# A change to a kernel

A Trainium2 kernel in Tile for eight cores. Each change is traced through the code before it is run; then its result is given, and at the end why.

## The inputs

From the reference program:

~~~python
kernel_name = 'mk_flamingo_gated_d1_seqx_r4_610644'
~~~

The reference program's inputs, by name, type and shape, before any split over the cores:

~~~text
x: bfloat16 [1, 2048, 256]
ctx_1024: bfloat16 [1, 1601, 256]
g_xattn: bfloat16 [1]
g_ffn: bfloat16 [1]
L0_xattn_Wq: bfloat16 [256, 32]
L0_xattn_bq: bfloat16 [32]
L0_xattn_Wk: bfloat16 [256, 32]
L0_xattn_bk: bfloat16 [32]
L0_xattn_Wv: bfloat16 [256, 32]
L0_xattn_bv: bfloat16 [32]
L0_xattn_Wo: bfloat16 [32, 256]
L0_xattn_bo: bfloat16 [256]
L0_ffn_router_w: bfloat16 [256, 8]
L0_ffn_router_b: bfloat16 [8]
L0_ffn_w1: bfloat16 [8, 256, 1024]
L0_ffn_b1: bfloat16 [8, 1024]
L0_ffn_w2: bfloat16 [8, 1024, 256]
L0_ffn_b2: bfloat16 [8, 256]
~~~

## The kernel

This version passes the check below.

~~~python
import concourse.bass as bass
import concourse.tile as tile
from concourse import mybir
from concourse.dve_ops import TENSOR_ADD_SAT
from concourse.masks import make_identity
from concourse.kernels.custom_comms.mesh import tile_mesh_allgather_device, tile_mesh_alltoall_device
F32 = mybir.dt.float32
BF16 = mybir.dt.bfloat16
ACTF = mybir.ActivationFunctionType
ALU = mybir.AluOpType
AX = mybir.AxisListType
ENG = mybir.EngineType
S = 2048
SK = 1601
D = 256
NT = 13
E = 8
DFF = 1024
TOPK = 512
SCALE = 1.0 / (32.0 ** 0.5)
GROUPS = [list(range(8))]
NPASS = 6
SUM_LO, SUM_HI = 1e-20, 1e20
LOCAL = 577
KW = [128, 128, 128, 128, 128, 65]
KWJ = [128, 128, 128, 128, 65] + [128] * 8
def input_shard_spec():
    return {"x": (None, ("core_a", "core_b", "hbm"), None)}
def kernel(tc, ins, outs):
    nc = tc.nc
    out = outs[0]
    ins = {k: v[:] for k, v in ins.items()}
    x = ins["x"][0]
    ctx = ins["ctx_1024"][0]
    with tc.sbuf_pool(name="const", bufs=1) as cp, \
            tc.sbuf_pool(name="work", bufs=2) as wp, \
            tc.manual_schedule(engines={ENG.PE, ENG.Activation, ENG.DVE, ENG.SP, ENG.Pool}):
        body(tc, nc, ins, out, x, ctx, cp, wp)
def body(tc, nc, ins, out, x, ctx, cp, wp):
    with tc.psum_pool(name="ps_h", bufs=2) as ps_h, \
            tc.psum_pool(name="ps_o", bufs=1) as ps_o, \
            tc.psum_pool(name="ps_m", bufs=1) as ps_m:
        x_sb = cp.tile([128, 2, D], BF16, name="x_sb")
        c_sb = cp.tile([128, 6, D], BF16, name="c_sb")
        wqkv = cp.tile([128, 3, 2, 32], BF16, name="wqkv")
        brow = cp.tile([1, 2, 32], BF16, name="brow")
        bvb = cp.tile([128, 32], BF16, name="bvb")
        wo = cp.tile([33, D], BF16, name="wo")
        gl = cp.tile([128, 2], BF16, name="gl")
        wr_b = cp.tile([128, 2, E], BF16, name="wr_b")
        rb_b = cp.tile([128, E], BF16, name="rb_b")
        b1n = cp.tile([64, 128], BF16, name="b1n")
        b2 = cp.tile([E, D], BF16, name="b2")
        warm = cp.tile([128, 1], F32, name="warm")
        dummy = cp.tile([128, 512], BF16, name="dummy")
        idb = cp.tile([128, 128], BF16, name="idb")
        mask = cp.tile([128, 8, 128], BF16, name="mask")
        def make_mask(name, off):
            m8 = cp.tile([128, 8], BF16, name=name)
            nc.gpsimd.memset(m8[:], 1.0)
            pat = [[-32, 2], [-4, 4]]
            v = m8[:].rearrange("p (a b) -> p a b", a=2)
            nc.gpsimd.affine_select(out=v, in_=v, pattern=pat, compare_op=ALU.is_ge, fill=0.0, base=-1 - off, channel_multiplier=1)
            pat = [[32, 2], [4, 4]]
            nc.gpsimd.affine_select(out=v, in_=v, pattern=pat, compare_op=ALU.is_ge, fill=0.0, base=4 + off, channel_multiplier=-1)
            return m8
        make_identity(nc, idb[:])
        m8 = make_mask("m8", 0)
        nc.gpsimd.dma_start(out=brow[:, 0], in_=ins["L0_xattn_bq"].unsqueeze(0))
        nc.gpsimd.dma_start(out=brow[:, 1], in_=ins["L0_xattn_bk"].unsqueeze(0))
        nc.vector.memset(warm[:], 0.0)
        nc.vector.memset(dummy[:], 0.0)
        wqa = cp.tile([128, 2, 2, 4, 32], BF16, name="wqa")
        nc.vector.memset(wqa[:], 0.0)
        rows = cp.tile([1, 2, 4, 32], BF16, name="rows")
        nc.vector.memset(rows[:], 0.0)
        nc.vector.memset(rows[:, 1, :, 0:1], 1.0)
        qpad = cp.tile([128, 4, 32], BF16, name="qpad")
        nc.vector.memset(qpad[:], 0.0)
        ones = cp.tile([128, 128], BF16, name="ones")
        nc.vector.memset(ones[:], 1.0)
        vas = [cp.tile([128, n, 8, 5], BF16, name=f"va{i}") for i, n in enumerate((4, 1))]
        for v in vas:
            nc.vector.memset(v[:], 1.0)
        kvo = cp.tile([128, 168], BF16, name="kvo")
        nc.vector.memset(kvo[:, 128:168], 1.0)
        kvg = cp.tile([128, 8, 168], BF16, name="kvg")
        ev = cp.tile([128, 8, 2], F32, name="ev")
        tha = cp.tile([128, 8, 2], F32, name="tha")
        ya = cp.tile([128, 8, D], BF16, name="ya")
        yc = cp.tile([128, 8, D], BF16, name="yc")
        opened = tc.collective(replica_groups=GROUPS, shared_outs=[kvg[:], ev[:], tha[:], ya[:], yc[:]], sems=6)
        cc = opened.__enter__()
        def gather(i, dst, src, pattern):
            cc.remote_dma_broadcast_einops(dst, src, remote_sem=cc.sems[i], repeat=pattern)
            cc.wait_inc(cc.sems[i], 16, acquire=[dst])
        nc.scalar.dma_start(out=wqkv[:, 0], in_=ins["L0_xattn_Wq"].rearrange("(k p) c -> p k c", p=128))
        nc.scalar.dma_start(out=wqkv[:, 1], in_=ins["L0_xattn_Wk"].rearrange("(k p) c -> p k c", p=128))
        nc.scalar.activation(warm[:], warm[:], ACTF.Exp)
        nc.sync.dma_start(out=x_sb[:, 0], in_=x[0:128])
        nc.sync.dma_start(out=c_sb[:, 0:2], in_=ctx[0:256].rearrange("(t p) d -> p t d", p=128))
        nc.sync.dma_start(out=c_sb[:, 2:4], in_=ctx[256:512].rearrange("(t p) d -> p t d", p=128))
        nc.scalar.dma_start(out=wqkv[:, 2], in_=ins["L0_xattn_Wv"].rearrange("(k p) c -> p k c", p=128))
        nc.scalar.dma_start(out=bvb[:], in_=ins["L0_xattn_bv"].partition_broadcast(128))
        pid = nc.sync.partition_id()
        nc.sync.dma_start(out=c_sb[:, 4], in_=ctx[bass.ds(pid * 128 + LOCAL, 128)])
        nc.sync.dma_start(out=c_sb[0:65, 5], in_=ctx[512:LOCAL])
        nc.sync.dma_start(out=x_sb[:, 1], in_=x[128:256])
        w1 = [cp.tile([128, 2, DFF], BF16, name=f"w1_{e}") for e in range(E)]
        w2 = [cp.tile([128, 8, D], BF16, name=f"w2_{e}") for e in range(E)]
        def load_w1(e):
            nc.sync.dma_start(out=w1[e][:], in_=ins["L0_ffn_w1"][e].rearrange("(k p) f -> p k f", p=128))
        nc.sync.dma_start(out=b1n[:], in_=ins["L0_ffn_b1"].rearrange("e (f p) -> (e f) p", p=128))
        nc.sync.dma_start(out=wo[0:32], in_=ins["L0_xattn_Wo"])
        nc.sync.dma_start(out=wo[32:33], in_=ins["L0_xattn_bo"].unsqueeze(0))
        nc.sync.dma_start(out=gl[:, 0:1], in_=ins["g_xattn"].partition_broadcast(128))
        nc.sync.dma_start(out=gl[:, 1:2], in_=ins["g_ffn"].partition_broadcast(128))
        nc.sync.dma_start(out=wr_b[:], in_=ins["L0_ffn_router_w"].rearrange("(k p) e -> p k e", p=128))
        nc.sync.dma_start(out=rb_b[:], in_=ins["L0_ffn_router_b"].partition_broadcast(128))
        nc.sync.dma_start(out=b2[:], in_=ins["L0_ffn_b2"])
        def load_weights():
            for e in range(E):
                load_w1(e)
            for e in range(E):
                nc.sync.dma_start(out=w2[e][:], in_=ins["L0_ffn_w2"][e].rearrange("(f p) d -> p f d", p=128))
        nc.vector.tensor_copy(mask[:], m8[:].unsqueeze(2).to_broadcast([128, 8, 128]))
        mhalf = cp.tile([128, 1], F32, name="mhalf")
        nc.gpsimd.memset(mhalf[:], -0.5)
        idf = cp.tile([128, 128], F32, name="idf")
        dsel = cp.tile([128, 16], BF16, name="dsel")
        dth = cp.tile([128, 16], F32, name="dth")
        thm = cp.tile([128, 1], F32, name="thm")
        dc = cp.tile([128, NPASS], F32, name="dc")
        thr = cp.tile([128, NPASS + 1], F32, name="thr")
        io16 = cp.tile([128, 16], F32, name="io16")
        mean_w = cp.tile([128, 128], BF16, name="mean_w")
        ots = [cp.tile([33, 128], BF16, name=f"ot{t}") for t in range(2)]
        def late_constants():
            make_identity(nc, idf[:])
            nc.gpsimd.iota(io16[:], [[1, 16]], base=1, channel_multiplier=0, allow_small_or_imprecise_dtypes=True)
            nc.gpsimd.memset(mean_w[:], 1.0 / D)
            for t in range(2):
                nc.gpsimd.memset(ots[t][32:33], 1.0)
        def search_constants():
            with nc.allow_low_precision("0 and 1"):
                nc.vector.tensor_reduce(dsel[:], idb[:].rearrange("p (r n) -> p n r", n=16), AX.X, ALU.add)
            nc.vector.tensor_tensor(dth[:], dsel[:], io16[:], ALU.mult)
            nc.vector.tensor_reduce(thm[:], dth[:], AX.X, ALU.add)
            for i in range(NPASS):
                d = (17.0 ** -(i + 2) if i + 1 < NPASS else 0.0) - 17.0 ** -(i + 1)
                nc.vector.tensor_scalar(dc[:, i:i + 1], thm[:], d, None, ALU.mult)
            nc.vector.tensor_scalar(thr[:, 0:1], thm[:], 1.0 / 17.0, None, ALU.mult)
        def stats(src, between=None):
            st = wp.tile([128, 6], F32, name="st", tag="st")
            mv = wp.tile([128, 2], F32, name="mv", tag="mv")
            nc.vector.bn_stats(st[:], src)
            nc.vector.bn_aggr(mv[:], st[:])
            if between is not None:
                between()
            rs = wp.tile([128, 1], F32, name="rs", tag="rs")
            ve = wp.tile([128, 1], F32, name="ve", tag="ve")
            nc.vector.tensor_scalar(ve[:], mv[:, 1:2], 1e-5, None, ALU.add)
            nc.gpsimd.tensor_tensor(rs[:], ve[:], mhalf[:], ALU.pow)
            return mv, rs
        cols = cp.tile([128, 2], F32, name="cols")
        xnt = cp.tile([128, 2, 2, 128], BF16, name="xnt")
        qbd = [cp.tile([128, 8, 128], BF16, name=f"qbd{t}") for t in range(2)]
        def qnorm(t):
            mv, rs = stats(x_sb[:, t])
            xn = wp.tile([128, D], BF16, name="xn", tag="xn")
            nc.vector.tensor_scalar(xn[:], x_sb[:, t], mv[:, 0:1], rs[:, 0:1], ALU.subtract, ALU.mult)
            return xn
        def qtr(t, xn):
            pxt = ps_m.tile([128, 2, 128], BF16, name="pxt", tag="m")
            for k in range(2):
                nc.tensor.transpose(pxt[:, k], xn[:, k * 128:(k + 1) * 128], idb[:])
            nc.vector.tensor_copy(xnt[:, t], pxt[:])
        def qproj(t):
            pq = ps_m.tile([128, 128], F32, name="pq", tag="m")
            for k in range(2):
                nc.tensor.matmul(pq[:], lhsT=wqa[:, 0, k].rearrange("p g r -> p (g r)"), rhs=xnt[:, t, k], start=k == 0, stop=k == 1)
            qt = wp.tile([128, 128], BF16, name="qt", tag="qt")
            nc.vector.tensor_scalar(qt[:], pq[:], cols[:, 0:1], None, ALU.add)
            qheads(t, qt)
        def qheads(t, qt):
            for a in range(2):
                hs = slice(4 * a, 4 * a + 4)
                nc.vector.tensor_tensor(qbd[t][:, hs], qt[:].unsqueeze(1).to_broadcast([128, 4, 128]), mask[:, hs], ALU.mult)
            if t == 1:
                m2 = make_mask("m2", 64)
                nc.gpsimd.tensor_tensor(m2[:], m2[:], m8[:], ALU.add)
                nc.gpsimd.tensor_tensor(qrow[:], qt[:].unsqueeze(1).to_broadcast([128, 8, 128]), m2[:].unsqueeze(2).to_broadcast([128, 8, 128]), ALU.mult)
        qrow = cp.tile([128, 8, 128], BF16, name="qrow")
        ct = [cp.tile([128, 6, 128], BF16, name=f"ct{k}") for k in range(2)]
        kts = [cp.tile([128, n], BF16, name=f"kt{i}") for i, n in enumerate((256, 256, 65))]
        ctf = [c[:].rearrange("p t q -> p (t q)") for c in ct]
        def kv_tr(js, act=False, pair=None):
            n = len(js)
            w = sum(KW[j] for j in js)
            o = js[0] * 128
            ptrs = [ps_h.tile([128, n * 128], BF16, name="ptr", tag="h") if pair is None else pair[:, k] for k in range(2)]
            for k in range(2):
                for i, j in enumerate(js):
                    nc.tensor.transpose(ptrs[k][:, i * 128:i * 128 + KW[j]], c_sb[0:KW[j], j, k * 128:(k + 1) * 128], idb[0:KW[j], 0:KW[j]])
            for k in range(2):
                ptr = ptrs[k]
                if act and k == 1:
                    nc.scalar.copy(ctf[1][:, o:o + w], ptr[:, 0:w])
                else:
                    nc.vector.tensor_copy(ctf[k][:, o:o + w], ptr[:, 0:w])
        def kv_k(pool, tag, js, dst, act=False):
            w = sum(KW[j] for j in js)
            o = js[0] * 128
            pk = pool.tile([128, w], F32, name="pk", tag=tag)
            for k in range(2):
                nc.tensor.matmul(pk[:], lhsT=wqa[:, 1, k].rearrange("p g r -> p (g r)"), rhs=ctf[k][:, o:o + w], start=k == 0, stop=k == 1)
            if act:
                nc.scalar.activation(dst, pk[:], ACTF.Identity, bias=cols[:, 1:2])
                yield
            c = 0
            for d in dst:
                n = d.shape[-1]
                nc.vector.tensor_scalar(d, pk[:, c:c + n], cols[:, 1:2], None, ALU.add)
                c += n
                yield
        def kv_v(pool, tag, js, dst):
            n = len(js)
            w = KW[js[0]]
            pv = pool.tile([128, n, 32], F32, name="pv", tag=tag)
            for i, j in enumerate(js):
                for k in range(2):
                    nc.tensor.matmul(pv[0:w, i], lhsT=ct[k][:, j, 0:w], rhs=wqkv[:, 2, k], start=k == 0, stop=k == 1)
            nc.vector.tensor_tensor(
                dst, pv[0:w, 0:n].rearrange("p t (h d) -> p t h d", h=8),
                bvb[0:w].rearrange("p (h d) -> p h d", h=8).unsqueeze(1).to_broadcast([w, n, 8, 4]), ALU.add)
        def ktile(j):
            return kts[j // 2][:, j % 2 * 128:j % 2 * 128 + KWJ[j]] if j < 5 else kvg[:, j - 5, 0:128]
        def vtile(j, h):
            return vas[j // 4][0:KWJ[j], j % 4, h] if j < 5 else kvg[:, j - 5, 128 + 5 * h:133 + 5 * h]
        x1 = cp.tile([128, 2, D], F32, name="x1")
        p_all = cp.tile([128, 2, E], F32, name="p_all")
        xtb = cp.tile([128, 2, 2, 128], BF16, name="xtb")
        tg = cp.tile([128, 2], F32, name="tg")
        wr = cp.tile([128, 2, E], F32, name="wr")
        rb = cp.tile([128, E], F32, name="rb")
        b1c = cp.tile([128, 64], F32, name="b1c")
        def scores(ps_s, t, j, mid=None):
            w = KWJ[j]
            s = ps_s.tile([128, 2, 512], F32, name="s", tag="s")
            for half in range(2):
                if half and mid is not None:
                    next(mid)
                nc.tensor.matmul(s[0:w, half], lhsT=ktile(j),
                                 rhs=qbd[t][:, 4 * half:4 * half + 4].rearrange("p h q -> p (h q)"), start=True, stop=True)
            return expo(s, w)
        def expo(s, w):
            ex = wp.tile([128, 8, 128], BF16, name="ex", tag="ex", bufs=4)
            nc.scalar.activation(ex[0:w].rearrange("p h q -> p (h q)"), s[0:w].rearrange("p a b -> p (a b)"), ACTF.Exp, scale=SCALE)
            return ex
        def scores_pair(ps_s, js):
            ss = [ps_s.tile([128, 2, 512], F32, name="s", tag="s") for _ in js]
            for i, j in enumerate(js):
                for half in range(2):
                    g = 64 * i + 32 * half
                    nc.tensor.matmul(ss[i][:, half], lhsT=ktile(j)[g:g + 32],
                                     rhs=qrow[g:g + 32, 4 * half:4 * half + 4].rearrange("p h q -> p (h q)"), start=True, stop=True)
            return [expo(s, 128) for s in ss]
        def av(o, ex, j, first, last):
            w = KWJ[j]
            for h in range(8):
                nc.tensor.matmul(o[:, h], lhsT=ex[0:w, h], rhs=vtile(j, h), start=first and h == 0,
                                 stop=last and h == 7, skip_group_check=True)
        okc = cp.tile([128, 2], F32, name="okc")
        oks = cp.tile([128, 2, 8], F32, name="oks")
        okb = cp.tile([128, 1], BF16, name="okb")
        flag = cp.tile([1, 1], mybir.dt.int32, name="flag")
        def okay_sums(t, o):
            nc.vector.tensor_scalar(oks[:, t], sums[:, t], SUM_LO, None, ALU.is_ge)
            nc.vector.scalar_tensor_tensor(oks[:, t], sums[:, t], SUM_HI, oks[:, t], ALU.is_le, ALU.mult, accum_out=okc[:, t:t + 1])
        def true_max(t):
            negm = wp.tile([128, 8], F32, name="negm", tag="negm")
            part = wp.tile([128, 4], F32, name="part", tag="part")
            for h in range(8):
                for c, keys in enumerate((kts[0][:], kts[1][:], kts[2][:], kvg[:, 0:4, 0:128], kvg[:, 4:8, 0:128])):
                    pm = ps_h.tile([128, 512], F32, name="pm", tag="h")
                    w = keys.free_size()
                    nc.tensor.matmul(pm[:, 0:w], lhsT=qbd[t][:, h], rhs=keys, start=True, stop=True)
                    d = negm[:, h:h + 1] if c == 0 else part[:, c - 1:c]
                    nc.vector.tensor_reduce(d, pm[:, 0:w], AX.X, ALU.max)
                for c in range(4):
                    nc.vector.tensor_tensor(negm[:, h:h + 1], negm[:, h:h + 1], part[:, c:c + 1], ALU.max)
            nc.vector.tensor_scalar(negm[:], negm[:], -1.0, None, ALU.mult)
            hilo = wp.tile([128, 8, 33], BF16, name="hilo", tag="hilo")
            nc.vector.memset(hilo[:], 0.0)
            nc.vector.tensor_copy(hilo[:, :, 0], negm[:])
            nc.vector.tensor_tensor(hilo[:, :, 32], negm[:], hilo[:, :, 0], ALU.subtract)
            for a in range(2):
                pr = ps_m.tile([33, 4, 128], F32, name="pr", tag="m")
                for i in range(4):
                    nc.tensor.matmul(pr[:, i], lhsT=hilo[:, 4 * a + i], rhs=idb[:], start=True, stop=True)
                d = qbd[t][0:33, 4 * a:4 * a + 4]
                nc.vector.tensor_tensor(d, d, pr[:], ALU.add)
        sums = cp.tile([128, 2, 8], F32, name="sums")
        mine = cp.tile([128, 2], F32, name="mine")
        def post(t, o):
            r = wp.tile([128, 8], F32, name="r", tag="r")
            nc.vector.tensor_copy(sums[:, t], o[:, :, 4])
            nc.vector.reciprocal(r[:], sums[:, t])
            on = wp.tile([128, 8, 4], BF16, name="on", tag="on")
            nc.vector.tensor_tensor(on[:], o[:, :, 0:4], r[:].unsqueeze(2).to_broadcast([128, 8, 4]), ALU.mult)
            yield
            pt = ps_m.tile([32, 128], BF16, name="pt", tag="m")
            nc.tensor.transpose(pt[:], on[:].rearrange("p h d -> p (h d)"), idb[:])
            nc.vector.tensor_copy(ots[t][0:32], pt[:])
            yield
            pp = ps_m.tile([128, D], F32, name="pp", tag="m")
            nc.tensor.matmul(pp[:], lhsT=ots[t][:], rhs=wo[:], start=True, stop=True)
            nc.vector.scalar_tensor_tensor(x1[:, t], pp[:], tg[:, 0:1], x_sb[:, t], ALU.mult, ALU.add)
            mv, rs = stats(x1[:, t])
            yield
            px = ps_m.tile([128, 2, 128], F32, name="px", tag="m")
            for k in range(2):
                nc.tensor.transpose(px[:, k], x1[:, t, k * 128:(k + 1) * 128], idf[:])
            xtf = wp.tile([128, 2, 128], F32, name="xtf", tag="xtf")
            nc.vector.tensor_copy(xtf[:], px[:])
            xb = wp.tile([128, D], BF16, name="xb", tag="xb")
            nc.vector.tensor_scalar(xb[:], x1[:, t], mv[:, 0:1], rs[:, 0:1], ALU.subtract, ALU.mult)
            yield
            pl = ps_m.tile([128, E], F32, name="pl", tag="m")
            for k in range(2):
                nc.tensor.matmul(pl[:], lhsT=xtf[:, k], rhs=wr[:, k], start=k == 0, stop=k == 1)
            if t == 0:
                yield
            pxb = ps_o.tile([128, 2, 128], BF16, name="pxb", tag="o") if t == 1 else ps_h.tile([128, 2, 128], BF16, name="pxb", tag="h")
            for k in range(2):
                nc.tensor.transpose(pxb[:, k], xb[:, k * 128:(k + 1) * 128], idb[:])
            if t == 0:
                nc.vector.tensor_copy(xtb[:, t], pxb[:])
                yield
            lg = wp.tile([128, E], F32, name="lg", tag="lg")
            nc.vector.scalar_tensor_tensor(lg[:], pl[:], rs[:, 0:1], rb[:], ALU.mult, ALU.add)
            nm = wp.tile([128, 1], F32, name="nm", tag="nm")
            nc.vector.tensor_reduce(nm[:], lg[:], AX.X, ALU.max, negate=True)
            ss = wp.tile([128, 1], F32, name="ss", tag="ss")
            nc.scalar.activation(lg[:], lg[:], ACTF.Exp, bias=nm[:], accum_out=ss[:])
            if t == 1:
                nc.vector.tensor_copy(xtb[:, t], pxb[:])
            rr = wp.tile([128, 1], F32, name="rr", tag="rr")
            nc.vector.reciprocal(rr[:], ss[:])
            nc.vector.tensor_scalar(p_all[:, t], lg[:], rr[:], None, ALU.mult)
        h1 = {}
        todo1 = [(t, g) for t in range(2) for g in range(16)]
        cnt = [0]
        def bank(name):
            cnt[0] += 1
            if ps_y is None:
                return (ps_m if cnt[0] % 3 == 0 else ps_h).tile([128, 512], F32, name=name, tag="m" if cnt[0] % 3 == 0 else "h")
            if cnt[0] % 2:
                return ps_h.tile([128, 512], F32, name=name, tag="h")
            return ps_y.tile([128, 512], F32, name=name, tag="y")
        ps_y = None
        def mm1(eng, hbank=False, ph=None):
            if not todo1:
                return
            t, g = todo1.pop(0)
            e, fq = divmod(g, 2)
            if fq == 0:
                h1[t, e] = cp.tile([128, 8, 128], BF16, name=f"h1_{t}_{e}")
            if ph is None:
                ph = ps_h.tile([128, 512], F32, name="ph", tag="h") if hbank else bank("ph")
            mm1_group(t, g, eng, ph)
        def mm1_group(t, g, eng, ph):
            e, fq = divmod(g, 2)
            ht = h1[t, e]
            ph = ph[:].rearrange("p (a b) -> p a b", a=4)
            for i in range(4):
                f = fq * 4 + i
                for k in range(2):
                    nc.tensor.matmul(ph[:, i], lhsT=w1[e][:, k, f * 128:(f + 1) * 128], rhs=xtb[:, t, k], start=k == 0, stop=k == 1)
            b = b1c[:, g * 4:g * 4 + 4]
            if eng[0] == "v":
                nc.vector.custom_op(TENSOR_ADD_SAT, out=ht[:, fq * 4:fq * 4 + 4], in0=ph,
                                    in1=b[:].unsqueeze(2).to_broadcast([128, 4, 128]), s0=float("inf"), s1=0.0)
            else:
                for i in range(4):
                    nc.scalar.activation(ht[:, fq * 4 + i], ph[:, i], ACTF.Relu, bias=b[:, i:i + 1])
        def wcopy(i, copy=nc.vector.tensor_copy):
            for k in range(2):
                copy(wqa[:, i, k, :, 1:17].rearrange("p (a h) c -> p a h c", a=2),
                                      wqkv[:, i, k].rearrange("p (h c) -> p h c", h=2).unsqueeze(1).to_broadcast([128, 2, 2, 16]))
        def brows(i):
            nc.vector.tensor_copy(rows[:, i, :, 1:17].rearrange("o (a h) c -> o a h c", a=2), brow[:, i].rearrange("o (h c) -> o h c", h=2).unsqueeze(1).to_broadcast([1, 2, 2, 16]))
        with tc.psum_pool(name="ps_s", bufs=2) as ps_s:
            pd = ps_m.tile([128, 512], F32, name="pd", tag="m")
            def spin(p, n, w=512):
                for i in range(n):
                    nc.tensor.matmul(p[:, 0:w], lhsT=dummy[:, 0:128], rhs=dummy[:, 0:w], start=True, stop=True)
            spin(pd, 4)
            pxr = ps_s.tile([128, 2, 128], BF16, name="pxr", tag="s")
            for k in range(2):
                nc.tensor.transpose(pxr[:, k], x_sb[:, 0, k * 128:(k + 1) * 128], idb[:])
            xrt = cp.tile([128, 2, 128], BF16, name="xrt")
            mv, rs = stats(x_sb[:, 0], lambda: nc.vector.tensor_copy(xrt[:], pxr[:]))
            spin(pd, 1)
            pw = ps_o.tile([128, 32], F32, name="pw", tag="o")
            for k in range(2):
                nc.tensor.matmul(pw[:], lhsT=ones[:], rhs=wqkv[:, 0, k], start=k == 0, stop=k == 1)
            csb = cp.tile([128, 32], F32, name="csb")
            nc.scalar.copy(csb[:], pw[:])
            pqn = ps_m.tile([128, 32], F32, name="pqn", tag="m")
            for k in range(2):
                nc.tensor.matmul(pqn[:], lhsT=xrt[:, k], rhs=wqkv[:, 0, k], start=k == 0, stop=k == 1)
            brows(0)
            qu = cp.tile([128, 32], F32, name="qu")
            nc.vector.scalar_tensor_tensor(qu[:], csb[:], mv[:, 0:1], pqn[:], ALU.mult, ALU.subtract)
            wcopy(1, nc.scalar.copy)
            nc.vector.tensor_scalar(qpad[:, 0:2, 1:17], qu[:].rearrange("p (h c) -> p h c", h=2), rs[:, 0:1], None, ALU.mult)
            brows(1)
            kv_tr([0, 1], act=True)
            pcol = ps_o.tile([128, 2], F32, name="pcol", tag="o")
            def bcol(c):
                nc.tensor.matmul(pcol[:, c:c + 1], lhsT=rows[:, c].rearrange("o g r -> o (g r)"), rhs=ones[0:1, 0:1], start=True, stop=True)
                return lambda: nc.vector.tensor_copy(cols[:, c:c + 1], pcol[:, c:c + 1])
            bcol(0)()
            pd2 = ps_s.tile([128, 512], F32, name="pd2", tag="s")
            spin(pd2, 1, 320)
            pq = ps_m.tile([128, 128], BF16, name="pq", tag="m")
            nc.tensor.transpose(pq[:], qpad[:].rearrange("p g r -> p (g r)"), idb[:])
            qt = wp.tile([128, 128], BF16, name="qt", tag="qt")
            nc.vector.tensor_scalar(qt[:], pq[:], -1.0, cols[:, 0:1], ALU.mult, ALU.add)
            def k0(j):
                pk = ps_s.tile([128, 128], F32, name="pk", tag="s")
                for k in range(2):
                    nc.tensor.matmul(pk[:], lhsT=wqa[:, 1, k].rearrange("p g r -> p (g r)"), rhs=ct[k][:, j], start=k == 0, stop=k == 1)
                return lambda: nc.scalar.activation(kts[0][:, j * 128:(j + 1) * 128], pk[:], ACTF.Identity, bias=cols[:, 1:2])
            bcol(1)()
            ka = k0(0)
            kb = k0(1)
            qheads(0, qt)
            ka()
            kb()
            kv_tr([2, 3], act=True)
            seq = [(0, j) for j in range(NT)] + [(1, j) for j in (4, 0, 1, 2, 3, 5, 6, 7, 8, 9, 10, 11, 12)]
            sh = [ps_m.tile([128, 512], F32, name="sa", tag="m"), ps_s.tile([128, 512], F32, name="sb", tag="s")]
            ex0 = wp.tile([128, 8, 128], BF16, name="ex", tag="ex", bufs=4)
            for a in range(2):
                nc.tensor.matmul(sh[a][:], lhsT=ktile(0), rhs=qbd[0][:, 4 * a:4 * a + 4].rearrange("p h q -> p (h q)"), start=True, stop=True)
                nc.scalar.activation(ex0[:, 4 * a:4 * a + 4].rearrange("p h q -> p (h q)"), sh[a][:], ACTF.Exp, scale=SCALE)
            pto = ps_o.tile([128, 2, 256], BF16, name="pto", tag="o")
            kv_tr([4, 5], pair=pto)
            next(kv_k(ps_h, "h", [2, 3], [kts[1][:]]))
            exs = {0: ex0, 1: scores(ps_s, 0, 1)}
            k45 = kv_k(ps_h, "h", [4, 5], [kvo[:, 0:128], kts[2][:]])
            next(k45)
            exs[2] = scores(ps_s, 0, 2)
            kv_v(ps_o, "o", [4], kvo[:, 128:168].rearrange("p (t h d) -> p t h d", t=1, h=8)[:, :, :, 0:4])
            gather(0, kvg[:], kvo[:], "R p f -> S p R f")
            nc.vector.memset(w1[0][:, 0, 0:1], 0.0)
            load_weights()
            kv_v(ps_m, "m", [0, 1, 2, 3], vas[0][:, :, :, 0:4])
            next(k45)
            wcopy(0)
            late_constants()
            o = {}
            gen = None
            for n, (t, j) in enumerate(seq):
                first, last = n % NT == 0, n % NT == NT - 1
                if first:
                    o[t] = ps_o.tile([128, 8, 5], F32, name="o", tag="o")
                if n == 12:
                    av(o[t], exs.pop(n), j, first, last)
                    gen = post(0, o[0])
                    next(gen)
                if n == 0:
                    exs[3] = scores(ps_s, *seq[3])
                if 1 < n <= 16 or n == 23:
                    exs[n + 2] = scores(ps_s, *seq[n + 2], mid=gen if 13 <= n <= 16 else None)
                if n in (18, 20, 22):
                    exs[n + 1], exs[n + 2] = scores_pair(ps_s, [seq[n + 1][1], seq[n + 2][1]])
                if n <= 16 and n != 12 or n == 25:
                    av(o[t], exs.pop(n), j, first, last)
                if n in (18, 20, 22, 24):
                    for i in (n - 1, n):
                        av(o[t], exs.pop(i), seq[i][1], False, False)
                if n == 2:
                    kv_v(ps_m, "m", [5], vas[1][0:65, :, :, 0:4])
                    xn1 = qnorm(1)
                if n == 5:
                    qtr(1, xn1)
                if n == 6:
                    qproj(1)
                if n == 7:
                    nc.vector.tensor_copy(wr[:], wr_b[:])
                    nc.vector.tensor_copy(rb[:], rb_b[:])
                    search_constants()
                if n == 8:
                    pcs = ps_m.tile([128, E], F32, name="pcs", tag="m")
                    for k in range(2):
                        nc.tensor.matmul(pcs[:], lhsT=mean_w[:], rhs=wr_b[:, k], start=k == 0, stop=k == 1)
                    nc.vector.tensor_tensor(wr[:], wr[:], pcs[:].unsqueeze(1).to_broadcast([128, 2, E]), ALU.subtract)
                if n == 10:
                    pb1 = ps_m.tile([128, 64], BF16, name="pb1", tag="m")
                    nc.tensor.transpose(pb1[:], b1n[:], idb[0:64, 0:64])
                    nc.vector.tensor_copy(b1c[:], pb1[:])
                if n == 10:
                    nc.scalar.activation(tg[:], gl[:], ACTF.Tanh)
                if n in (12, 18):
                    next(gen, None)
                if n == 16:
                    okay_sums(0, o[0])
                if n == 25:
                    gen = post(1, o[1])
                    next(gen)
                if n >= 16:
                    mm1("v")
                if n in (18, 20, 22):
                    mm1("v")
        def spread(ev):
            evr = wp.tile([128, 2, 8, 16], F32, name="evr", tag="evr", bufs=1)
            nc.vector.tensor_copy(evr[:], ev[:].rearrange("p r t -> p t r").unsqueeze(3).to_broadcast([128, 2, 8, 16]))
            pvl = ps_m.tile([128, 2, 128], F32, name="pvl", tag="m")
            for t in range(2):
                nc.tensor.matmul(pvl[:, t], lhsT=evr[:, t].rearrange("p r n -> p (r n)"), rhs=idf[:], start=True, stop=True)
            return pvl
        def count(pvl, i):
            cm = wp.tile([128, 256], BF16, name="cm", tag="cm")
            cn = wp.tile([128, 1], BF16, name="cn", tag="cn")
            with nc.allow_low_precision("counts up to 256 are exact in bf16"):
                nc.vector.tensor_scalar(cm[:], pvl[:].rearrange("p a b -> p (a b)"), thr[:, i:i + 1], None, ALU.is_ge, ALU.add, accum_out=cn[:])
            u = wp.tile([128, 1], F32, name="u", tag="u")
            nc.vector.tensor_tensor(u[:], thr[:, i:i + 1], dc[:, i:i + 1], ALU.add)
            return cn, u
        def narrow(pc, cn, u, i):
            nc.tensor.matmul(pc[:], lhsT=cn[:].to_broadcast([128, 128]), rhs=dsel[:], start=True, stop=True)
            ok = wp.tile([128, 16], F32, name="ok", tag="ok")
            nk = wp.tile([128, 1], F32, name="nk", tag="nk")
            nc.vector.tensor_scalar(ok[:], pc[:], float(TOPK) - 0.5, None, ALU.is_ge, ALU.add, accum_out=nk[:])
            nxt = thr[:, i + 1:i + 2] if i < NPASS - 1 else mine[:, 0:1]
            nc.vector.scalar_tensor_tensor(nxt, nk[:], 17.0 ** -(i + 1), u[:], ALU.mult, ALU.add)
        gtb = cp.tile([128, 2, E], BF16, name="gtb")
        gtt = cp.tile([E, 2, 128], BF16, name="gtt")
        okm = cp.tile([1, 1], F32, name="okm")
        def gate_values(tha):
            nc.vector.tensor_tensor(gt[:], p_all[:], tha[:, :, 0:1].rearrange("p a b -> p (b a)").unsqueeze(1).to_broadcast([128, 2, E]), ALU.is_ge)
            nc.vector.scalar_tensor_tensor(gt[:], gt[:], tg[:, 1:2], p_all[:], ALU.mult, ALU.mult)
            nc.vector.tensor_copy(gtb[:], gt[:])
        def gate_rows(copy):
            pg = ps_m.tile([E, 2, 128], BF16, name="pg", tag="m")
            for t in range(2):
                nc.tensor.transpose(pg[:, t], gtb[:, t], idb[:])
            copy(gtt[:], pg[:])
        gt = cp.tile([128, 2, E], F32, name="gt")
        y = cp.tile([128, 2, D], BF16, name="y")
        ov = out[0].rearrange("(r t p) d -> t p r d", p=128, t=2)
        def redo():
            for t in range(2):
                true_max(t)
                o2 = ps_o.tile([128, 8, 5], F32, name="o2", tag="o")
                for j in range(NT):
                    w = KWJ[j]
                    ex = wp.tile([128, 8, 128], BF16, name="ex", tag="ex", bufs=4)
                    for a in range(2):
                        sh = ps_h.tile([128, 512], F32, name="sh", tag="h")
                        nc.tensor.matmul(sh[0:w], lhsT=ktile(j), rhs=qbd[t][:, 4 * a:4 * a + 4].rearrange("p h q -> p (h q)"), start=True, stop=True)
                        nc.scalar.activation(ex[0:w, 4 * a:4 * a + 4].rearrange("p h q -> p (h q)"), sh[0:w], ACTF.Exp, scale=SCALE)
                    av(o2, ex, j, j == 0, j == NT - 1)
                for _ in post(t, o2):
                    pass
            for t in range(2):
                for g in range(16):
                    mm1_group(t, g, "a", ps_h.tile([128, 512], F32, name="ph", tag="h"))
            ev2 = cp.tile([128, 8, 2], F32, name="ev2")
            tile_mesh_alltoall_device(tc, ev2[:], p_all[:], "R p t S -> S p R t", replica_groups=GROUPS)
            pvl = spread(ev2)
            for i in range(NPASS):
                cn, u = count(pvl, i)
                narrow(ps_o.tile([128, 16], F32, name="pc", tag="o"), cn, u, i)
            tha2 = cp.tile([128, 8, 2], F32, name="tha2")
            tile_mesh_allgather_device(tc, tha2[:], mine[:], "R p f -> S p R f", replica_groups=GROUPS)
            gate_values(tha2)
            gate_rows(nc.vector.tensor_copy)
            pb = ps_m.tile([128, 2, D], F32, name="pb", tag="m")
            for t in range(2):
                nc.tensor.matmul(pb[:, t], lhsT=gtt[:, t], rhs=b2[:], start=True, stop=True)
            nc.vector.tensor_tensor(x1[:], x1[:], pb[:], ALU.add)
            for t in range(2):
                for e in range(E):
                    py = ps_h.tile([128, 512], F32, name="py", tag="h")
                    for f in range(8):
                        nc.tensor.matmul(py[:, 0:D], lhsT=h1[t, e][:, f], rhs=w2[e][:, f], start=f == 0, stop=f == 7)
                    dst = y[:, t] if e == E - 1 else x1[:, t]
                    nc.vector.scalar_tensor_tensor(dst, py[:, 0:D], gt[:, t, e:e + 1], x1[:, t], ALU.mult, ALU.add)
                yr = cp.tile([128, 8, D], BF16, name=f"yr{t}")
                tile_mesh_allgather_device(tc, yr[:], y[:, t], "R p d -> S p R d", replica_groups=GROUPS)
                nc.sync.dma_start(out=ov[t], in_=yr[:])
        with tc.psum_pool(name="ps_y", bufs=4, reuse_waits="tile") as ps_y:
            def mm2(t, e):
                py = (ps_y.tile([128, 512], F32, name="py", tag="y") if t == 0 or e >= 4 else ps_h.tile([128, 512], F32, name="py", tag="h"))[:].rearrange("p (a b) -> p a b", a=2)
                pys.append(py)
                for i in range(2):
                    for f in range(8):
                        nc.tensor.matmul(py[:, i], lhsT=h1[t, e + i][:, f], rhs=w2[e + i][:, f], start=f == 0, stop=f == 7)
                        if f % 4 == 3:
                            yield
            def mm2h(c):
                for e0, ne in ((0, 4), (4, 4)) if c == 0 else ((0, 2), (2, 2), (4, 1), (5, 1), (6, 1), (7, 1)):
                    py = (ps_h.tile([128, 512], F32, name="py", tag="h") if c == 1 and e0 < 4 else ps_y.tile([128, 512], F32, name="py", tag="y"))[:].rearrange("p (a b) -> p a b", a=4)
                    for i in range(ne):
                        e = e0 + i
                        pyb[c, e] = py[:, i]
                        for f in range(8):
                            nc.tensor.matmul(py[:, i], lhsT=h1[1, e][:, f], rhs=w2[e][:, f, c * 128:(c + 1) * 128], start=f == 0, stop=f == 7)
                    yield
            yb = [cp.tile([128, 128], BF16, name=f"yb{c}") for c in range(2)]
            def quanta():
                for e in (0, 2, 4, 6):
                    yield from mm2(0, e)
            work2 = quanta()
            turn = [0]
            def fill():
                turn[0] ^= 1
                if turn[0] and len(todo1) > 16:
                    mm1("a", hbank=True)
                else:
                    next(work2, None)
            pyb = {}
            STT = nc.vector.scalar_tensor_tensor
            acc = cp.tile([128, 2, D], F32, name="acc")
            def gates(t, cs, get, dst):
                def g(e):
                    return gt[:, t, e:e + 1]
                xx, aa = x1[:, t, cs], acc[:, t, cs]
                nc.vector.tensor_scalar(aa, get(1), g(1), None, ALU.mult)
                STT(xx, get(0), g(0), xx, ALU.mult, ALU.add)
                STT(aa, get(3), g(3), aa, ALU.mult, ALU.add)
                STT(xx, get(2), g(2), xx, ALU.mult, ALU.add)
                STT(xx, get(4), g(4), xx, ALU.mult, ALU.add)
                STT(aa, get(5), g(5), aa, ALU.mult, ALU.add)
                yield
                nc.vector.tensor_tensor(xx, xx, aa, ALU.add)
                STT(xx, get(6), g(6), xx, ALU.mult, ALU.add)
                STT(dst, get(7), g(7), xx, ALU.mult, ALU.add)
            pys = []
            for k in range(5):
                if k:
                    next(gen, None)
                if k == 3:
                    okay_sums(1, o[1])
                    nc.vector.tensor_tensor(okb[:], okc[:, 0:1], okc[:, 1:2], ALU.add)
                for _ in range((2, 1, 1, 2, 2)[k]):
                    fill()
            cc.remote_dma_broadcast_einops(ev[:], p_all[:], remote_sem=cc.sems[1], rearrange="R p t S -> S p R t")
            cc.wait_inc(cc.sems[1], 16, acquire=[ev[:]])
            pf = ps_m.tile([128, 1], F32, name="pf", tag="m")
            nc.tensor.matmul(pf[:], lhsT=ones[:], rhs=okb[:], start=True, stop=True)
            nc.vector.tensor_copy(mine[:, 1:2], pf[:])
            while len(todo1) > 16:
                mm1("a", hbank=True)
            mm1("a")
            mm1("v")
            mm1("a")
            fill()
            pvl = spread(ev)
            for i in range(NPASS):
                cn, u = count(pvl, i)
                pc = ps_o.tile([128, 16], F32, name="pc", tag="o")
                mm1("a", hbank=True)
                fill()
                narrow(pc, cn, u, i)
            gather(2, tha[:], mine[:], "R p f -> S p R f")
            for eng in "av":
                mm1(eng, hbank=True)
                fill()
            gate_values(tha)
            mm1("a", hbank=True)
            fill()
            gate_rows(nc.scalar.copy)
            ga = gates(0, slice(0, D), lambda e: pys[e // 2][:, e % 2], y[:, 0])
            mm1("a", hbank=True)
            fill()
            next(ga)
            for eng, b in ("v", ps_y), ("a", ps_y), ("v", ps_h):
                mm1(eng, ph=b.tile([128, 512], F32, name="ph", tag="h" if b is ps_h else "y"))
                fill()
            assert not todo1
            for _ in work2:
                pass
            pb = ps_m.tile([128, 2, D], F32, name="pb", tag="m")
            for t in range(2):
                nc.tensor.matmul(pb[:, t], lhsT=gtt[:, t], rhs=b2[:], start=True, stop=True)
            nc.vector.tensor_tensor(x1[:], x1[:], pb[:], ALU.add)
            next(ga, None)
            nc.vector.tensor_reduce(okm[:], tha[0:1, :, 1], AX.X, ALU.min)
            nc.vector.tensor_copy(flag[:], okm[:])
            gather(3, ya[:], y[:, 0], "R p d -> S p R d")
            nc.sync.dma_start(out=ov[0], in_=ya[:])
            for c in range(2):
                for _ in mm2h(c):
                    pass
                for _ in gates(1, slice(c * 128, (c + 1) * 128), lambda e: pyb[c, e], yb[c][:]):
                    pass
                gather(4 + c, yc[:, :, c * 128:(c + 1) * 128], yb[c][:], "R p d -> S p R d")
            opened.__exit__(None, None, None)
            okay = nc.values_load(flag[:], min_val=0, max_val=2048)
            nc.sync.dma_start(out=ov[1], in_=yc[:])
            with tc.If(okay != 2048, preferred_fallthrough_block=False):
                redo()
~~~

## The check

Each version is built for the chip and then run in the instruction-level simulator with its race detector on. The run must end, and the outputs must be finite and agree with the reference within bounds. A version can fail by a data race, a semaphore race, a deadlock, NaN or inf, wrong values, a read of memory that it has not written, or a refusal by the build. The simulator fills memory that was never written with NaN and refuses most reads of bytes that still belong to an earlier tile. Tile gives a tile its slot at its first write; tiles of one tag take their slots in the order in which the code first writes them, while other ready work may be reordered; a deadlock over slots is found when the kernel is built. The race detector takes semaphore waits and drains, with what follows from them, as order. Queue order serves between TensorE's matmuls and transposes, except in the row-tile case below; on another engine it does not order a compute instruction's write after an earlier compute instruction's read, whatever the distance. It also counts as data races, when nothing orders them, two engines on one PSUM bank and 32-partition quadrant, reads included; two matmuls from different row tiles of one tiling mode into one bank and quadrant; and two Pool instructions in which different Q7 cores both read or both write the same 16 partitions, the cores being counted from each operand's start partition. A wait on an engine's compute instruction covers its earlier compute instructions. Most reads of SBUF or PSUM bytes last written under another tensor's name are refused, padding included.

## Change 1, to the kernel above

~~~diff
--- before.py
+++ after.py
@@ -72,9 +72,9 @@
         nc.vector.memset(dummy[:], 0.0)
         wqa = cp.tile([128, 2, 2, 4, 32], BF16, name="wqa")
         nc.vector.memset(wqa[:], 0.0)
-        rows = cp.tile([1, 2, 4, 32], BF16, name="rows")
+        rows = cp.tile([128, 2, 4, 32], BF16, name="rows")
         nc.vector.memset(rows[:], 0.0)
-        nc.vector.memset(rows[:, 1, :, 0:1], 1.0)
+        nc.vector.memset(rows[0:1, 1, :, 0:1], 1.0)
         qpad = cp.tile([128, 4, 32], BF16, name="qpad")
         nc.vector.memset(qpad[:], 0.0)
         ones = cp.tile([128, 128], BF16, name="ones")
@@ -389,7 +389,7 @@
                 copy(wqa[:, i, k, :, 1:17].rearrange("p (a h) c -> p a h c", a=2),
                                       wqkv[:, i, k].rearrange("p (h c) -> p h c", h=2).unsqueeze(1).to_broadcast([128, 2, 2, 16]))
         def brows(i):
-            nc.vector.tensor_copy(rows[:, i, :, 1:17].rearrange("o (a h) c -> o a h c", a=2), brow[:, i].rearrange("o (h c) -> o h c", h=2).unsqueeze(1).to_broadcast([1, 2, 2, 16]))
+            nc.vector.tensor_copy(rows[0:1, i, :, 1:17].rearrange("o (a h) c -> o a h c", a=2), brow[:, i].rearrange("o (h c) -> o h c", h=2).unsqueeze(1).to_broadcast([1, 2, 2, 16]))
         with tc.psum_pool(name="ps_s", bufs=2) as ps_s:
             pd = ps_m.tile([128, 512], F32, name="pd", tag="m")
             def spin(p, n, w=512):
@@ -419,7 +419,7 @@
             kv_tr([0, 1], act=True)
             pcol = ps_o.tile([128, 2], F32, name="pcol", tag="o")
             def bcol(c):
-                nc.tensor.matmul(pcol[:, c:c + 1], lhsT=rows[:, c].rearrange("o g r -> o (g r)"), rhs=ones[0:1, 0:1], start=True, stop=True)
+                nc.tensor.matmul(pcol[:, c:c + 1], lhsT=rows[:, c].rearrange("o g r -> o (g r)"), rhs=ones[:, 0:1], start=True, stop=True)
                 return lambda: nc.vector.tensor_copy(cols[:, c:c + 1], pcol[:, c:c + 1])
             bcol(0)()
             pd2 = ps_s.tile([128, 512], F32, name="pd2", tag="s")
@@ -473,15 +473,17 @@
                     next(gen)
                 if n == 0:
                     exs[3] = scores(ps_s, *seq[3])
-                if 1 < n <= 16 or n == 23:
-                    exs[n + 2] = scores(ps_s, *seq[n + 2], mid=gen if 13 <= n <= 16 else None)
-                if n in (18, 20, 22):
+                if 1 < n <= 15:
+                    exs[n + 2] = scores(ps_s, *seq[n + 2], mid=gen if n >= 13 else None)
+                if n == 16:
+                    next(gen)
+                if n in (17, 19, 21, 23):
                     exs[n + 1], exs[n + 2] = scores_pair(ps_s, [seq[n + 1][1], seq[n + 2][1]])
-                if n <= 16 and n != 12 or n == 25:
+                if n <= 17 and n != 12:
                     av(o[t], exs.pop(n), j, first, last)
-                if n in (18, 20, 22, 24):
+                if n in (19, 21, 23, 25):
                     for i in (n - 1, n):
-                        av(o[t], exs.pop(i), seq[i][1], False, False)
+                        av(o[t], exs.pop(i), seq[i][1], False, i == 25)
                 if n == 2:
                     kv_v(ps_m, "m", [5], vas[1][0:65, :, :, 0:4])
                     xn1 = qnorm(1)
@@ -504,7 +506,7 @@
                     nc.vector.tensor_copy(b1c[:], pb1[:])
                 if n == 10:
                     nc.scalar.activation(tg[:], gl[:], ACTF.Tanh)
-                if n in (12, 18):
+                if n in (12, 17):
                     next(gen, None)
                 if n == 16:
                     okay_sums(0, o[0])
@@ -513,14 +515,14 @@
                     next(gen)
                 if n >= 16:
                     mm1("v")
-                if n in (18, 20, 22):
+                if n in (17, 19, 21):
                     mm1("v")
         def spread(ev):
             evr = wp.tile([128, 2, 8, 16], F32, name="evr", tag="evr", bufs=1)
             nc.vector.tensor_copy(evr[:], ev[:].rearrange("p r t -> p t r").unsqueeze(3).to_broadcast([128, 2, 8, 16]))
             pvl = ps_m.tile([128, 2, 128], F32, name="pvl", tag="m")
             for t in range(2):
-                nc.tensor.matmul(pvl[:, t], lhsT=evr[:, t].rearrange("p r n -> p (r n)"), rhs=idf[:], start=True, stop=True)
+                nc.tensor.transpose(pvl[:, t], evr[:, t].rearrange("p r n -> p (r n)"), idf[:])
             return pvl
         def count(pvl, i):
             cm = wp.tile([128, 256], BF16, name="cm", tag="cm")
~~~

### Trace

1. The diff, in order.
 - `rows` goes from `[1, 2, 4, 32]` to `[128, 2, 4, 32]`; the memset of ones is cut to `rows[0:1, 1, :, 0:1]`.
 - `brows` writes `rows[0:1, i, :, 1:17]`.
 - `bcol` contracts over 128 partitions with `ones[:, 0:1]`, into `pcol` (ps_o, tag "o").
 - The loop over `seq` moves single scores to n = 2..15, a bare `next(gen)` to n = 16, pairs to n = 17, 19, 21, 23, and `av` calls to match (tags "s", "ex", "o").
 - The draining `next(gen, None)` moves from 18 to 17, the extra `mm1("v")` from 18, 20, 22 to 17, 19, 21 (tags "h", "m").
 - `spread` uses `nc.tensor.transpose` into `pvl` (ps_m) where a matmul with the identity stood.

2. `rows`: are partitions 1..127 written before PE reads them? `nc.vector.memset(rows[:], 0.0)` now covers all 128 partitions under that name. Partition 0 then gets ones at column 0 of c = 1 and the bias from `brow[:, i]`, both on partition 0. `ones` is memset whole to 1.0. The product for output row m is rows[0, c, m] * 1 plus 127 terms 0 * 1, so the old value. Operands: lhsT [128, 128] bf16, rhs [128, 1] bf16, output [128, 1] fp32 in one bank; legal. The language already reserves a one-partition tile's bytes on every partition, so space does not grow.

3. Does `bcol(1)` disturb column 0 of `pcol`? `start=True` clears written-bits over the bank, not data, as the Trainium skill's PSUM page states, and `bcol(0)()` has issued its copy of column 0 first. Bank sharing between that DVE read and the next PE write is a dependency that Tile tracks within one tile. Going from 1 row to 128 makes the matmul a full-height one, so no new row tile appears.

4. Is each `exs` entry made once and consumed once? `seq` has 26 entries.
 - Made before the loop: 0, 1, 2. n = 0: 3. n = 2..15: 4..17. n = 17: 18, 19. n = 19: 20, 21. n = 21: 22, 23. n = 23: 24, 25.
 - Consumed: n = 0..17 each their own (12 in its own branch); n = 19: 18, 19; n = 21: 20, 21; n = 23: 22, 23; n = 25: 24, 25.
 Nothing is missing or popped twice.

5. Do the accumulation flags hold? `first` is true at n = 13, which goes through `n <= 17 and n != 12`. The stop comes at `i == 25`, h = 7. `post(1, o[1])` is created at n = 25 after that `av`, so `o[1]` is complete in program order when `sums` copies it.

6. Can the four "ex" slots deadlock? At n = 17, 17 is live when 18 and 19 are written: three slots. At n = 19: 18, 19, 20, 21 are live, four; 20 and 21 take slots of 16 and 17, whose `av` calls were issued at n = 16 and 17, ahead on PE. At n = 23: 22..25, with 20 and 21 consumed at n = 21. The limit is met and not passed, and no `av` that must free a slot stands behind the score that needs it.

7. "s" has two slots of two banks. The pair at n = 17 follows the scores for 16 and 17, whose Exp calls were issued at n = 14 and 15. The pair's four row tiles g = 0, 32, 64, 96 write `ss[i][:, half]`, four different banks, so different row tiles do not share a bank. Between n = 17 and n = 19 the reuse goes through the Exp reads. The last users before ps_y are now a pair; each of its tiles has an Exp reader on which the release depends.

8. Are the new pair members valid? Order t = 1 gives n = 18 → j 5, 19 → 6, ..., 24 → 11, 25 → 12. All are j ≥ 5, so `ktile(j)` is `kvg[:, j - 5, 0:128]` with 128 keys, and `expo(s, 128)` matches. j = 5 and j = 12 formerly went through full `scores`, and the others change between i = 0 and i = 1: does the upper half carry the same heads? `wcopy` broadcasts over a = 2, so groups 2 and 3 repeat groups 0 and 1; `brows` repeats the bias alike. `qrow` uses `m2 + m8`, with `m2` made at offset 64, so rows 64..127 hold the same masked queries. Row 0 of a group has ones in the keys, but the mask starts at `base=-1 - off`, which zeroes that query row. Either position gives the same scores. `qrow` is written in `qproj(1)` at n = 6, well before n = 17.

9. Does bare `next(gen)` at n = 16 raise StopIteration? For t = 0 `post` yields six times: after `on`, `ots`, stats, `xb`, `pl`, `xtb`. Calls: n = 12 twice (yields 1, 2), n = 13, 14, 15 inside `scores` (3, 4, 5), n = 16 (6), n = 17 runs to the end, guarded by None. The bare call lands on the sixth yield. It also issues the `xtb[:, 0]` copy before the first `mm1("v")` at n = 16, as that matmul needs.

10. `pl` holds the only "m" slot from n = 15 until `lg` reads it at n = 17. Could `mm1` ask for "m" in between? `bank` takes ps_m when `cnt % 3 == 0`: n = 16 is count 1, n = 17 counts 2 and 3, and the third comes after `next(gen, None)` has issued the `lg` read. So no cycle. Later: n = 19 counts 5, 6; n = 21 counts 8, 9; n = 24 is 12; n = 25 is 13, and the next user, `pt`, follows. Total 13, as before, so the later `todo1` arithmetic (3 more for t = 0, then 16) is unchanged.

11. PE and DVE around n = 16: PE transposes into `pxb`, DVE copies it, PE runs `av(16)`, then `mm1` waits for the copy. On DVE the copy stands ahead of `okay_sums` and the `mm1` evacuation. No wait points backwards. `okay_sums(0)` reads `sums[:, 0]` written at n = 12.

12. `spread`: evr is fp32 [128, 128] per t, `idf` fp32, `pvl` fp32; input and output dtypes agree, which transposes require as the Trainium skill's PSUM page states. The result is in.T, the same as evr.T times identity. Two transposes into one bank may each clear bits; nothing accumulates there, and columns 0..127 keep their data. `idf` is built in `late_constants`, and `redo` calls the same function with legal operands.

13. Weighing: the riskiest access is the full "ex" ring together with the earlier pair at n = 17, closed by `n <= 17 and n != 12`, which puts the `av` of 16 and 17 on PE before the pair at n = 19. The generator count and the "m" slot also close. No fault was found; the forecast is that the check is passed.

Verdict before the run: it passes the check (chance of passing: 90 in 100).

### Result

The version passed the check.

## Why change 1 passed

A near version deadlocked:

~~~text
concourse.bass_interp.DeadlockException: Deadlock detected!
Tile ph_723 (needed by I-724, InstMatmult from kernel.py::379) is waiting for a slot of tag 'm' of pool 'ps_m' (bufs=1); all of that tag's slots are held by pl_655.
If the tiles on a line above must be live at the same time, raise bufs= for their tag or give some of them another tag.
Core 0, ins I-725, InstMatmult from kernel.py::379 deadlocked waiting for instruction I-724, InstMatmult from kernel.py::379 to start in instruction I-725
Core 0, ins I-726, InstMatmult from kernel.py::379 deadlocked waiting for instruction I-725, InstMatmult from kernel.py::379 to start in instruction I-726
[cut]
~~~

From that version to this one:

~~~diff
--- before.py
+++ after.py
@@ -507,5 +507,5 @@
                 if n == 10:
                     nc.scalar.activation(tg[:], gl[:], ACTF.Tanh)
-                if n in (12, 18):
+                if n in (12, 17):
                     next(gen, None)
                 if n == 16:
~~~

The place most easily broken is the single "m" slot of `ps_m`. `pl` takes it inside `post(0, o[0])` after the fifth resume's start, and its only reader, the `scalar_tensor_tensor` into `lg`, comes after the sixth yield. Six resumes (n = 12 twice, 13, 14, 15, 16) stop just before that reader. `bank` then gives `ps_m` to every third call: n = 16 is call 1, and n = 17, with the added `if n in (17, 19, 21): mm1("v")`, makes calls 2 and 3. Call 3 therefore asks for "m" at n = 17.

`if n in (12, 17): next(gen, None)` stands before those calls, so the `lg` read is issued first and `pl` can be released. The near version differs only in `(12, 18)`: the seventh resume comes an iteration after call 3. Its message says this: `ph_723` waits for tag 'm' of `ps_m` (bufs=1), held by `pl_655`. Tiles of a tag are first written in code order, and the release of `pl` depends on a reader that the code issues later on DVE, which `tc.manual_schedule` keeps behind the evacuation of that `ph`, so the build finds the cycle. The rule comes from the check's text, from the code's `bufs=1`, `cnt[0] % 3` and `tc.manual_schedule`, and from the message.

The trace in hindsight. The forecast was right. Step 10 decided it: counts 1, then 2 and 3 at n = 17, with the `lg` read ahead of call 3; the near run confirms that exact collision.

Step 10 is true in "`pl` holds the only "m" slot from n = 15": the resume at n = 15 is the fifth and ends at the yield after the `pl` matmuls, so that stands; its counts 5, 6, 8, 9, 12, 13 recount correctly.

Step 6 is true in "20 and 21 take slots of 16 and 17": with four slots in order, 18 to 21 fill all four, and 20 and 21 do take those of 16 and 17, so this too stands.

The pass settles the "ex" ring and the row-tile pairs for the simulator; chip behaviour is not run.

To carry over. When a change moves a generator's resume or adds calls that rotate over pools, count which call lands on a one-slot tag, and check that the last reader of that slot's holder is issued before that call.
